# A change to a kernel

A Trainium2 kernel in Tile for eight cores. Each change is traced through the code before it is run; then its result is given, and at the end why.

## The inputs

From the reference program:

~~~python
kernel_name = 'mk_sandwich_d1_jaxref_r8_e3bcec'
~~~

The reference program's inputs, by name, type and shape, before any split over the cores:

~~~text
L0_attn_x: bfloat16 [8, 1024, 128]
L0_attn_W_in: bfloat16 [512, 128]
L0_attn_conv_w: bfloat16 [256, 4]
L0_attn_conv_b: bfloat16 [256]
L0_attn_W_x: bfloat16 [96, 256]
L0_attn_W_dt: bfloat16 [256, 64]
L0_attn_b_dt: bfloat16 [256]
L0_attn_A_log: bfloat16 [256, 16]
L0_attn_Dp: bfloat16 [256]
L0_attn_W_out: bfloat16 [128, 256]
L0_ffn_Wqkv: bfloat16 [384, 128]
L0_ffn_bqkv: bfloat16 [384]
L0_ffn_Wo: bfloat16 [128, 128]
L0_ffn_bo: bfloat16 [128]
L0_ffn_g1: bfloat16 [128]
L0_ffn_be1: bfloat16 [128]
L0_ffn_g2: bfloat16 [128]
L0_ffn_be2: bfloat16 [128]
L0_ffn_Wg: bfloat16 [8, 128]
L0_ffn_W1: bfloat16 [8, 128, 512]
L0_ffn_b1: bfloat16 [8, 512]
L0_ffn_W2: bfloat16 [8, 512, 128]
L0_ffn_b2: bfloat16 [8, 128]
~~~

## The kernel

This version passes the check below.

~~~python
from contextlib import ExitStack
import numpy as np
import concourse.bass as bass
import concourse.tile as tile
from concourse import mybir
F32 = mybir.dt.float32
F16 = mybir.dt.float16
BF16 = mybir.dt.bfloat16
I16 = mybir.dt.int16
ALU = mybir.AluOpType
AF = mybir.ActivationFunctionType
AX = mybir.AxisListType
PSUM = bass.MemoryType.PSUM
GROUP = [list(range(8))]
EPS = 1e-5
TS = [4, 3, 1]
OFF = [0, 4, 7]
NDIR = 2
BIG = 1e30
def input_shard_spec():
    return {"L0_attn_x": (("core_a", "core_b", "hbm"), None, None)}
def bc(ap, dim, n):
    shape = list(ap.shape)
    shape.insert(dim, n)
    return ap.unsqueeze(dim).broadcast_to(shape)
def kernel(tc, ins, outs):
    nc = tc.nc
    out = outs[0]
    I = {k.replace("L0_attn_", "a_").replace("L0_ffn_", "f_"): v for k, v in ins.items()}
    V, S_, G, TE, SY = nc.vector, nc.scalar, nc.gpsimd, nc.tensor, nc.sync
    eye = np.eye(128, dtype=np.float32)
    bfn = mybir.dt.np(BF16)
    m32 = np.where((np.arange(32)[:, None] % 4) == (np.arange(32)[None, :] % 4), 0.0, -BIG)
    neg = np.zeros((128, 8, 128), np.float32)
    for e in range(8):
        neg[e, e, :] = -BIG
    wts = np.tile(np.arange(8, 0, -1, dtype=np.float32)[None, :], (128, 1))
    cnp = np.concatenate([
        eye.astype(np.float16).view(np.int16),
        eye.astype(bfn).view(np.int16),
        np.tile(m32, (4, 1)).astype(bfn).view(np.int16),
        wts.astype(np.float16).view(np.int16),
    ], axis=1)
    const_d = nc.inline_tensor(np.ascontiguousarray(cnp), name="constpack")
    neg_d = nc.inline_tensor(np.ascontiguousarray(neg[:8].astype(bfn)), name="negpack")
    NCON = cnp.shape[1]
    bcd = nc.dram_tensor("bc_bounce", [2, 32, 512], F16)
    zdd = nc.dram_tensor("diag_bounce", [128, 64, 128], F16)
    evd = [nc.dram_tensor(f"gather{k}", [8, 128, T * 128], BF16) for k, T in enumerate(TS)]
    with ExitStack() as es:
        cst = es.enter_context(tc.tile_pool(name="cst", bufs=1))
        sp = es.enter_context(tc.tile_pool(name="sp", bufs=4))
        tl = es.enter_context(tc.tile_pool(name="tl", bufs=1))
        pst = es.enter_context(tc.tile_pool(name="pst", bufs=4, space=PSUM))
        psb = es.enter_context(tc.tile_pool(name="psb", bufs=2, space=PSUM))
        psy = es.enter_context(tc.tile_pool(name="psy", bufs=1, space=PSUM))
        es.enter_context(nc.allow_non_contiguous_dma(reason="small and diagonal transfers"))
        def PT(shape, dt=F32):
            return pst.tile(shape, dt, name="pt", tag="pt")
        xs = cst.tile([128, 8, 128], BF16, name="xs")
        for k, T in enumerate(TS):
            SY.dma_start(xs[:, OFF[k]:OFF[k] + T, :], I["a_x"][0, 128 * OFF[k]:128 * (OFF[k] + T), :].rearrange("(p t) c -> p t c", t=T))
        con = cst.tile([128, NCON], I16, name="con")
        S_.dma_start(con[:], const_d[:, :])
        ident = con[:, 0:128].bitcast(F16)
        identb = con[:, 128:256].bitcast(BF16)
        mask32 = con[:, 256:288].bitcast(BF16)
        wts8 = con[:, 288:296].bitcast(F16)
        win = cst.tile([128, 4, 128], BF16, name="win")
        S_.dma_start(win[:], I["a_W_in"].rearrange("(j p) c -> p j c", p=128))
        cw = cst.tile([128, 2, 4], BF16, name="cw")
        S_.dma_start(cw[:], I["a_conv_w"].rearrange("(j p) k -> p j k", p=128))
        vrow = cst.tile([43, 128], BF16, name="vrow")
        r0 = 0
        for nm, n in (("a_conv_b", 2), ("a_b_dt", 2), ("a_Dp", 2), ("f_bqkv", 3), ("f_g1", 1), ("f_be1", 1)):
            SY.dma_start(vrow[r0:r0 + n, :], I[nm].rearrange("(j p) -> j p", p=128))
            r0 += n
        SY.dma_start(vrow[11:43, :], I["f_b1"].rearrange("e (f t) -> (e t) f", t=4) if False else I["f_b1"].rearrange("e (t f) -> (e t) f", f=128))
        wx = cst.tile([96, 256], BF16, name="wx")
        S_.dma_start(wx[:], I["a_W_x"][:, :])
        wdt = cst.tile([128, 2, 64], BF16, name="wdt")
        S_.dma_start(wdt[:], I["a_W_dt"].rearrange("(j p) r -> p j r", p=128))
        alog = cst.tile([128, 2, 16], BF16, name="alog")
        S_.dma_start(alog[:], I["a_A_log"].rearrange("(j p) n -> p j n", p=128))
        zt = cst.tile([128, 2048], F16, name="zt")
        G.memset(zt[:].bitcast(F32), 0.0)
        SY.dma_start(zdd[:, :, :].rearrange("p a b -> p (a b)").rearrange("p (r f) -> p r f", r=4), bc(zt[:], 1, 4))
        wout = cst.tile([128, 256], BF16, name="wout")
        SY.dma_start(wout[:], I["a_W_out"][:, :])
        wqkv = cst.tile([128, 3, 128], BF16, name="wqkv")
        SY.dma_start(wqkv[:], I["f_Wqkv"].rearrange("(j p) c -> p j c", p=128))
        wo = cst.tile([128, 128], BF16, name="wo")
        SY.dma_start(wo[:], I["f_Wo"][:, :])
        borow = cst.tile([1, 128], BF16, name="borow")
        SY.dma_start(borow[:], I["f_bo"][:].unsqueeze(0))
        wg = cst.tile([8, 128], BF16, name="wg")
        SY.dma_start(wg[:], I["f_Wg"][:, :])
        b2 = cst.tile([8, 128], BF16, name="b2")
        SY.dma_start(b2[:], I["f_b2"][:, :])
        negs = cst.tile([8, 8, 128], BF16, name="negs")
        SY.dma_start(negs[:], neg_d[:, :, :])
        gb2 = cst.tile([128, 2, 128], BF16, name="gb2")
        for k, nm in enumerate(["f_g2", "f_be2"]):
            SY.dma_start(gb2[:, k, :], I[nm][:].unsqueeze(0).broadcast_to([128, 128]))
        epst = cst.tile([128, 1], F32, name="epst")
        V.memset(epst[:], EPS)
        onesr = cst.tile([1, 128], BF16, name="onesr")
        V.memset(onesr[:], 1.0)
        zrow = cst.tile([1, 512], BF16, name="zrow")
        V.memset(zrow[:], 0.0)
        junk = cst.tile([128, 128], F16, name="junk")
        def rstd(dst, src, scale=1.0):
            S_.activation(dst, src, AF.Ln, bias=epst[:, 0:1], scale=scale)
            S_.activation(dst, dst, AF.Exp, scale=-0.5)
        st0 = cst.tile([128, 8, 6], F32, name="st0")
        mv0 = cst.tile([128, 8, 2], F32, name="mv0")
        rs0 = cst.tile([128, 8], F32, name="rs0")
        x0 = cst.tile([128, 8, 128], F16, name="x0")
        for t in range(8):
            V.bn_stats(st0[:, t, :], xs[:, t, :])
        for t in range(8):
            V.bn_aggr(mv0[:, t, :], st0[:, t, :])
        rstd(rs0[:], mv0[:, :, 1])
        aneg = cst.tile([128, 2, 16], F32, name="aneg")
        S_.activation(aneg[:], alog[:], AF.Exp)
        nmean = cst.tile([128, 8], F32, name="nmean")
        for t in range(8):
            V.tensor_scalar(x0[:, t, :], xs[:, t, :], mv0[:, t, 0:1], rs0[:, t:t + 1], ALU.subtract, ALU.mult)
        V.tensor_scalar(nmean[:], mv0[:, :, 0], -1.0, None, ALU.mult)
        V.tensor_scalar(aneg[:], aneg[:], -1.0, None, ALU.mult)
        wkT = cst.tile([128, 2, 4, 128], F16, name="wkT")
        wzT = cst.tile([128, 2, 128], F16, name="wzT")
        wxT = cst.tile([128, 2, 32], F16, name="wxT")
        wdelT = cst.tile([128, 2, 256], F16, name="wdelT")
        cw32 = cst.tile([128, 2, 4], F32, name="cw32")
        G.tensor_copy(cw32[:], cw[:])
        wsc = cst.tile([128, 2, 4, 128], F16, name="wsc")
        for j in range(2):
            for k in range(4):
                G.tensor_scalar(wsc[:, j, k, :], win[:, j, :], cw32[:, j, k:k + 1], 0.0, ALU.mult, ALU.add)
        pk = PT([128, 2, 4, 128], F16)
        for j in range(2):
            for k in range(4):
                TE.transpose(pk[:, j, k, :], wsc[:, j, k, :], ident)
        V.tensor_copy(wkT[:], pk[:])
        pz = PT([128, 2, 128], BF16)
        for j in range(2):
            TE.transpose(pz[:, j, :], win[:, 2 + j, :], identb)
        S_.copy(wzT[:], pz[:])
        vec = cst.tile([128, 43], F32, name="vec")
        pv_ = PT([128, 44], BF16)
        TE.transpose(pv_[:, 0:43], vrow[:], identb[:43, :43])
        S_.copy(vec[:], pv_[:, 0:43])
        px = PT([128, 2, 96], BF16)
        for j in range(2):
            TE.transpose(px[:, j, :], wx[:, j * 128:(j + 1) * 128], identb[:96, :96])
        S_.copy(wxT[:], px[:, :, 64:96])
        pdt = PT([64, 2, 128], BF16)
        for j in range(2):
            TE.transpose(pdt[:, j, :], wdt[:, j, :], identb)
        wdtT = cst.tile([64, 256], BF16, name="wdtT")
        S_.copy(wdtT[:], pdt[:].rearrange("r j d -> r (j d)"))
        pdl = PT([128, 2, 256])
        for j in range(2):
            TE.matmul(pdl[:, j, :], wx[:64, j * 128:(j + 1) * 128], wdtT[:], start=True, stop=True)
        S_.copy(wdelT[:], pdl[:])
        xc16 = cst.tile([128, 2, 1024], F16, name="xc16")
        zs16 = cst.tile([128, 2, 1024], F16, name="zs16")
        delta = cst.tile([128, 2, 1024], F32, name="delta")
        u16 = cst.tile([128, 2, 1024], F16, name="u16")
        uT = cst.tile([128, 8, 256], F16, name="uT")
        x0T = cst.tile([128, 1032], F16, name="x0T")
        V.memset(x0T[:, 0:8], 0.0)
        pT = PT([128, 1024], F16)
        for t in range(8):
            TE.transpose(pT[:, t * 128:(t + 1) * 128], x0[:, t, :], ident)
        for k, T in enumerate(TS):
            b0 = 128 * OFF[k]
            V.tensor_copy(x0T[:, 8 + b0:8 + b0 + 128 * T].rearrange("c (p t) -> c t p", t=T),
                          pT[:, b0:b0 + 128 * T].rearrange("c (t p) -> c t p", t=T))
        for j in range(2):
            for hf in range(2):
                pm = PT([128, 512])
                for k in range(4):
                    o = 8 + hf * 512 - 3 + k
                    TE.matmul(pm[:], wkT[:, j, k, :], x0T[:, o:o + 512], start=(k == 0), stop=(k == 3))
                S_.activation(xc16[:, j, hf * 512:hf * 512 + 512], pm[:], AF.Silu, bias=vec[:, j:j + 1])
        bc16 = cst.tile([32, 2, 512], F16, name="bc16")
        for hf in range(2):
            pm = PT([32, 512])
            for j in range(2):
                TE.matmul(pm[:], wxT[:, j, :], xc16[:, j, hf * 512:hf * 512 + 512], start=(j == 0), stop=(j == 1))
            V.tensor_copy(bc16[:, hf, :], pm[:])
            SY.dma_start(bcd[hf], bc16[:, hf, :])
        for j in range(2):
            for hf in range(2):
                pm = PT([128, 512])
                TE.matmul(pm[:], wzT[:, j, :], x0T[:, 8 + hf * 512:8 + hf * 512 + 512], start=True, stop=True)
                S_.activation(zs16[:, j, hf * 512:hf * 512 + 512], pm[:], AF.Silu)
        for hf in range(2):
            for jo in range(2):
                sl = slice(hf * 512, hf * 512 + 512)
                pm = PT([128, 512])
                for j in range(2):
                    TE.matmul(pm[:], wdelT[:, j, jo * 128:(jo + 1) * 128], xc16[:, j, sl], start=(j == 0), stop=(j == 1))
                S_.activation(delta[:, jo, sl], pm[:], AF.Softplus, bias=vec[:, 2 + jo:3 + jo])
                V.tensor_tensor(u16[:, jo, sl], delta[:, jo, sl], xc16[:, jo, sl], ALU.mult)
            pu = PT([128, 4, 256], F16)
            for b in range(4):
                for j in range(2):
                    TE.transpose(pu[:, b, j * 128:(j + 1) * 128], u16[:, j, hf * 512 + b * 128:hf * 512 + (b + 1) * 128], ident)
            V.tensor_copy(uT[:, 4 * hf:4 * hf + 4, :], pu[:])
        cbc = [cst.tile([128, 16, 512], F16, name=f"cbc{h}") for h in range(2)]
        dgb = [cst.tile([128, 16, 4, 128], F16, name=f"dgb{h}") for h in range(2)]
        bbc = cst.tile([128, NDIR, 512], F16, name="bbc")
        SY.dma_start(bbc[:], bcd[0, 0:NDIR, :].unsqueeze(0).broadcast_to([128, NDIR, 512]))
        for hf in range(2):
            for q in range(4):
                SY.dma_start(cbc[hf][:, 4 * q:4 * q + 4, :], bcd[hf, 16 + 4 * q:20 + 4 * q, :].unsqueeze(0).broadcast_to([128, 4, 512]))
                n0 = max(4 * q, NDIR) if hf == 0 else 4 * q
                nn = 4 * q + 4 - n0
                zv = bass.AP(zdd, n0 * 4 * 128, [[4 * 128, nn], [128, 4], [64 * 128 + 1, 128], [1, 1]])
                SY.dma_start(zv, bc16[n0:n0 + nn, hf, :].rearrange("n (b p) -> n b p", p=128).unsqueeze(3))
                SY.dma_start(dgb[hf][:, n0:n0 + nn, :, :].rearrange("p a b c -> p (a b c)"),
                             zdd[:, 4 * n0:4 * (n0 + nn), :].rearrange("p a b -> p (a b)"))
        w1 = cst.tile([128, 8, 512], BF16, name="w1")
        SY.dma_start(w1[:], I["f_W1"].rearrange("e c f -> c e f"))
        w2 = cst.tile([128, 8, 4, 128], BF16, name="w2")
        SY.dma_start(w2[:], I["f_W2"].rearrange("e (t f) c -> f e t c", f=128))
        woutT = cst.tile([128, 2, 128], F16, name="woutT")
        wqkvT = cst.tile([128, 3, 128], F16, name="wqkvT")
        woT = cst.tile([128, 128], F16, name="woT")
        wgT = cst.tile([128, 8], F16, name="wgT")
        ddp = cst.tile([128, 2, 128], BF16, name="ddp")
        for j in range(2):
            G.tensor_scalar(ddp[:, j, :], identb, vec[:, 4 + j:5 + j], 0.0, ALU.mult, ALU.add)
        po = PT([128, 6, 128], BF16)
        for j in range(2):
            TE.transpose(po[:, j, :], wout[:, j * 128:(j + 1) * 128], identb)
        for j in range(3):
            TE.transpose(po[:, 2 + j, :], wqkv[:, j, :], identb)
        TE.transpose(po[:, 5, :], wo[:], identb)
        wsum = cst.tile([128, 3], F32, name="wsum")
        V.tensor_reduce(wsum[:, 0:2], po[:, 0:2, :], AX.X, ALU.add)
        V.tensor_reduce(wsum[:, 2:3], po[:, 5, :], AX.X, ALU.add)
        V.tensor_scalar(wsum[:], wsum[:], -1.0 / 128.0, None, ALU.mult)
        for j in range(2):
            S_.activation(woutT[:, j, :], po[:, j, :], AF.Identity, bias=wsum[:, j:j + 1])
        S_.activation(woT[:], po[:, 5, :], AF.Identity, bias=wsum[:, 2:3])
        qsc = float(1.0 / np.sqrt(32.0))
        S_.activation(wqkvT[:, 0, :], po[:, 2, :], AF.Copy, scale=qsc)
        S_.copy(wqkvT[:, 1:3, :], po[:, 3:5, :])
        qb = cst.tile([128, 1], F32, name="qb")
        V.tensor_scalar(qb[:], vec[:, 6:7], qsc, None, ALU.mult)
        pg = PT([128, 8], BF16)
        TE.transpose(pg[:], wg[:], identb[:8, :8])
        S_.copy(wgT[:], pg[:])
        bvc = cst.tile([128, 1], F16, name="bvc")
        V.tensor_copy(bvc[:], vec[:, 8:9])
        pbo = PT([1, 128])
        TE.matmul(pbo[:], bvc[:], woT[:], start=True, stop=True)
        bo32 = cst.tile([1, 128], F32, name="bo32")
        bos = cst.tile([1, 1], F32, name="bos")
        V.tensor_tensor(bo32[:], pbo[:], borow[:], ALU.add)
        V.tensor_reduce(bos[:], bo32[:], AX.X, ALU.add)
        V.tensor_scalar(bos[:], bos[:], -1.0 / 128.0, None, ALU.mult)
        bo16 = cst.tile([1, 128], F16, name="bo16")
        V.tensor_scalar(bo16[:], bo32[:], bos[:, 0:1], None, ALU.add)
        ones16 = cst.tile([1, 128], F16, name="ones16")
        V.memset(ones16[:], 1.0)
        hst = cst.tile([128, 16, 2], F16, name="hst")
        sb = [cst.tile([128, T, 2, 128], F16, name=f"sb{k}") for k, T in enumerate(TS)]
        rb = [cst.tile([128, T, 2, 128], F16, name=f"rb{k}") for k, T in enumerate(TS)]
        NCH = len(TS)
        cc = es.enter_context(tc.collective(replica_groups=GROUP, shared_outs=[r[:] for r in rb] + [e[:, :, :] for e in evd], sems=2 * NCH))
        ypt = {}
        def scan(k):
            T, o0 = TS[k], OFF[k]
            L = 128 * T
            l0 = 128 * o0
            hf = o0 // 4
            lo = l0 - 512 * hf
            yp = psy.tile([128, 2, 512], F32, name="yp", tag="yp")
            ypt[k] = yp
            for j in range(2):
                TE.matmul(yp[:, j, :L], ddp[:, j, :], xc16[:, j, l0:l0 + L], start=True, stop=False)
            for n in range(16):
                h = sp.tile([128, 2, 512], F16, name="h", tag="h")
                direct = hf == 0 and n < NDIR
                for j in range(2):
                    a = sp.tile([128, 512], F32, name="a", tag="a", bufs=8)
                    S_.activation(a[:, :L], delta[:, j, l0:l0 + L], AF.Exp, scale=aneg[:, j, n:n + 1])
                    if direct:
                        b = sp.tile([128, 512], F16, name="b", tag="b", bufs=2)
                        V.tensor_tensor(b[:, :L], u16[:, j, l0:l0 + L], bbc[:, n, lo:lo + L], ALU.mult)
                    else:
                        b = psb.tile([128, 512], F32, name="pb", tag="pb")
                        for i in range(T):
                            TE.matmul(b[:, 128 * i:128 * i + 128], uT[:, o0 + i, j * 128:(j + 1) * 128], dgb[hf][:, n, (o0 + i) % 4, :], start=True, stop=True)
                    init = 0.0 if k == 0 else hst[:, n, j:j + 1]
                    V.tensor_tensor_scan(h[:, j, :L], a[:, :L], b[:, :L], init, ALU.mult, ALU.add)
                if k + 1 < NCH:
                    S_.copy(hst[:, n, :], h[:, :, L - 1])
                ch = sp.tile([128, 2, 512], F16, name="ch", tag="ch")
                G.tensor_tensor(ch[:, :, :L], h[:, :, :L], bc(cbc[hf][:, n, lo:lo + L], 1, 2), ALU.mult)
                for j in range(2):
                    TE.matmul(yp[:, j, :L], ident, ch[:, j, :L], start=False, stop=(n == 15))
                yield
        def tail(k):
            T, o0 = TS[k], OFF[k]
            L = 128 * T
            l0 = 128 * o0
            yp = ypt[k]
            yz = tl.tile([128, 2, 4, 128], F16, name="yz", tag="yz")
            for j in range(2):
                V.tensor_tensor(yz[:, j, :T, :].rearrange("d t p -> d p t"), yp[:, j, :L].rearrange("d (p t) -> d p t", t=T),
                                zs16[:, j, l0:l0 + L].rearrange("d (p t) -> d p t", t=T), ALU.mult)
            pout = PT([128, 4, 128])
            for t in range(T):
                for j in range(2):
                    TE.matmul(pout[:, t, :], yz[:, j, t, :], woutT[:, j, :], start=(j == 0), stop=(j == 1))
            ss = tl.tile([128, 6, 4], F32, name="ss", tag="ss", bufs=2)
            for t in range(T):
                S_.activation(junk[:], pout[:, t, :], AF.Square, accum_out=ss[:, 0, t:t + 1])
            rstd(ss[:, 1, :T], ss[:, 0, :T], 1.0 / 128.0)
            for t in range(T):
                V.scalar_tensor_tensor(sb[k][:, t, 0, :], pout[:, t, :], ss[:, 1, t:t + 1], xs[:, o0 + t, :], ALU.mult, ALU.add)
            for t in range(T):
                S_.activation(junk[:], sb[k][:, t, 0, :], AF.Square, bias=nmean[:, o0 + t:o0 + t + 1], accum_out=ss[:, 2, t:t + 1])
            rstd(ss[:, 3, :T], ss[:, 2, :T], 1.0 / 128.0)
            for t in range(T):
                V.tensor_scalar(sb[k][:, t, 1, :], sb[k][:, t, 0, :], mv0[:, o0 + t, 0:1], ss[:, 3, t:t + 1], ALU.subtract, ALU.mult)
            inc = cc.remote_dma_broadcast_einops(rb[k][:].rearrange("p t w c -> p (t w c)"), sb[k][:].rearrange("p t w c -> p (t w c)"),
                                                 remote_sem=cc.sems[2 * k], rearrange="R (S g a) f -> S (g R a) f", sizes={"g": 4, "a": 4})
            cc.wait_inc(cc.sems[2 * k], inc, acquire=[rb[k][:]])
            yield
            r = rb[k]
            pT = PT([128, 512], F16)
            for t in range(T):
                TE.transpose(pT[:, t * 128:(t + 1) * 128], r[:, t, 1, :], ident)
            x2T = tl.tile([128, 512], F16, name="x2T", tag="x2T")
            V.tensor_copy(x2T[:, :L], pT[:, :L])
            qT = tl.tile([128, 512], F16, name="qT", tag="qT")
            kT = tl.tile([128, 512], F16, name="kT", tag="kT")
            vv = tl.tile([128, 4, 128], F16, name="vv", tag="vv")
            pq, pkk, pv = PT([128, 512]), PT([128, 512]), PT([128, 4, 128])
            TE.matmul(pq[:, :L], wqkvT[:, 0, :], x2T[:, :L], start=True, stop=True)
            TE.matmul(pkk[:, :L], wqkvT[:, 1, :], x2T[:, :L], start=True, stop=True)
            S_.activation(qT[:, :L], pq[:, :L], AF.Identity, bias=qb[:, 0:1])
            V.tensor_scalar(kT[:, :L], pkk[:, :L], vec[:, 7:8], None, ALU.add)
            for t in range(T):
                TE.matmul(pv[:, t, :], x2T[:, t * 128:(t + 1) * 128], wqkvT[:, 2, :], start=True, stop=True)
            S_.copy(vv[:, :T, :], pv[:, :T, :])
            yield
            Sp = [PT([128, 4, 32]) for h in range(4)]
            for h in range(4):
                TE.matmul(Sp[h][:, :T, :], identb, bc(mask32, 1, T), start=True, stop=False, skip_group_check=True)
                for t in range(T):
                    for g in range(4):
                        c0 = t * 128 + 32 * g
                        TE.matmul(Sp[h][32 * g:32 * g + 32, t, :], qT[32 * h:32 * h + 32, c0:c0 + 32], kT[32 * h:32 * h + 32, c0:c0 + 32],
                                  start=False, stop=True, tile_position=(32 * h, 32 * g), skip_group_check=True)
            mx = tl.tile([128, 4, 4], F32, name="mx", tag="mx")
            sm = tl.tile([128, 4, 4], F32, name="sm", tag="sm")
            Sx = tl.tile([128, 4, 4, 32], F32, name="Sx", tag="Sx")
            E16 = tl.tile([128, 4, 4, 32], F16, name="E16", tag="E16")
            P16 = tl.tile([128, 4, 4, 32], F16, name="P16", tag="P16")
            PTr = tl.tile([128, 4, 4, 32], F16, name="PTr", tag="PTr")
            for h in range(4):
                V.tensor_reduce(mx[:, h, :T], Sp[h][:, :T, :], AX.X, ALU.max)
                V.tensor_tensor(Sx[:, h, :T, :], Sp[h][:, :T, :], bc(mx[:, h, :T], 2, 32), ALU.subtract)
            yield
            S_.activation(E16[:, :, :T, :], Sx[:, :, :T, :], AF.Exp)
            V.tensor_reduce(sm[:, :, :T], E16[:, :, :T, :], AX.X, ALU.add)
            V.reciprocal(sm[:, :, :T], sm[:, :, :T])
            V.tensor_tensor(P16[:, :, :T, :], E16[:, :, :T, :], bc(sm[:, :, :T], 3, 32), ALU.mult)
            V.transpose(PTr[:, :, :T, :], P16[:, :, :T, :])
            O = [PT([128, 4, 32]) for g in range(4)]
            oT = tl.tile([128, 4, 4, 32], F16, name="oT", tag="oT")
            for g in range(4):
                for t in range(T):
                    for h in range(4):
                        TE.matmul(O[g][32 * h:32 * h + 32, t, :], vv[32 * g:32 * g + 32, t, 32 * h:32 * h + 32], PTr[32 * g:32 * g + 32, h, t, :],
                                  start=True, stop=True, tile_position=(32 * g, 32 * h), skip_group_check=True)
                S_.copy(oT[:, :T, g, :], O[g][:, :T, :])
            yield
            py = PT([128, 4, 128])
            for t in range(T):
                TE.matmul(py[:, t, :], oT[:, t, :, :], woT[:], start=True, stop=False)
                TE.matmul(py[:, t, :], ones16[:], bo16[:], start=False, stop=False)
                TE.matmul(py[:, t, :], x2T[:, t * 128:(t + 1) * 128], ident, start=False, stop=True)
            for t in range(T):
                S_.activation(junk[:], py[:, t, :], AF.Square, accum_out=ss[:, 4, t:t + 1])
            rstd(ss[:, 5, :T], ss[:, 4, :T], 1.0 / 128.0)
            yn = tl.tile([128, 4, 128], F16, name="yn", tag="yn")
            for t in range(T):
                S_.activation(yn[:, t, :], py[:, t, :], AF.Copy, scale=ss[:, 5, t:t + 1])
            pyT = PT([128, 512], F16)
            for t in range(T):
                TE.transpose(pyT[:, t * 128:(t + 1) * 128], yn[:, t, :], ident)
            yT = tl.tile([128, 512], F16, name="yT", tag="yT")
            V.tensor_scalar(yT[:, :L], pyT[:, :L], vec[:, 9:10], vec[:, 10:11], ALU.mult, ALU.add)
            yield
            lg = PT([128, 4, 8])
            for t in range(T):
                TE.matmul(lg[:, t, :], yT[:, t * 128:(t + 1) * 128], wgT[:], start=True, stop=True)
            m1 = tl.tile([128, 4], F32, name="m1", tag="m1")
            mk = tl.tile([128, 4, 8], F32, name="mk", tag="mk")
            mkb = tl.tile([128, 4, 8], BF16, name="mkb", tag="mkb")
            V.tensor_reduce(m1[:, :T], lg[:, :T, :], AX.X, ALU.max)
            V.tensor_tensor(mk[:, :T, :], lg[:, :T, :], bc(m1[:, :T], 2, 8), ALU.is_equal)
            V.tensor_tensor(mk[:, :T, :], mk[:, :T, :], bc(wts8, 1, T), ALU.mult)
            V.tensor_reduce(m1[:, :T], mk[:, :T, :], AX.X, ALU.max)
            V.tensor_tensor(mkb[:, :T, :], mk[:, :T, :], bc(m1[:, :T], 2, 8), ALU.is_equal)
            pmk = PT([8, 512], BF16)
            for t in range(T):
                TE.transpose(pmk[:, t * 128:(t + 1) * 128], mkb[:, t, :], identb)
            mT = tl.tile([8, 512], BF16, name="mT", tag="mT")
            nmT = tl.tile([8, 512], BF16, name="nmT", tag="nmT")
            V.tensor_copy(mT[:, :L], pmk[:, :L])
            V.tensor_scalar(nmT[:, :L], pmk[:, :L], -1.0, 1.0, ALU.mult, ALU.add)
            yield
            acc = PT([128, 4, 128])
            TE.matmul(acc[:, :T, :], onesr[:], zrow[:, :L], start=True, stop=False, skip_group_check=True)
            for t in range(T):
                TE.matmul(acc[:, t, :], yT[:, t * 128:(t + 1) * 128], ident, start=False, stop=False, skip_group_check=True)
                TE.matmul(acc[:, t, :], mT[:, t * 128:(t + 1) * 128], b2[:], start=False, stop=False, skip_group_check=True)
            last = k == NCH - 1
            for e in range(8):
                for f in range(4):
                    ph = PT([128, 512])
                    TE.matmul(ph[:, :L], w1[:, e, f * 128:(f + 1) * 128], yT[:, :L], start=True, stop=False)
                    TE.matmul(ph[:, :L], negs[:, e, :], nmT[:, :L], start=False, stop=True)
                    h16 = tl.tile([128, 512], F16, name="h16", tag="h16", bufs=4)
                    bcol = vec[:, 11 + 4 * e + f:12 + 4 * e + f]
                    if last and f % 2 == 1:
                        V.tensor_scalar(h16[:, :L], ph[:, :L], bcol, 0.0, ALU.add, ALU.max)
                    else:
                        S_.activation(h16[:, :L], ph[:, :L], AF.Relu, bias=bcol)
                    for t in range(T):
                        TE.matmul(acc[:, t, :], h16[:, t * 128:(t + 1) * 128], w2[:, e, f, :], start=False, stop=(e == 7 and f == 3), skip_group_check=True)
                yield
            st = tl.tile([128, 4, 6], F32, name="st", tag="st")
            mv = tl.tile([128, 4, 2], F32, name="mv", tag="mv")
            rs = tl.tile([128, 4], F32, name="rs", tag="rs")
            z = tl.tile([128, 4, 128], F16, name="z", tag="z")
            for t in range(T):
                V.bn_stats(st[:, t, :], acc[:, t, :])
            for t in range(T):
                V.bn_aggr(mv[:, t, :], st[:, t, :])
            rstd(rs[:, :T], mv[:, :T, 1])
            for t in range(T):
                V.tensor_scalar(z[:, t, :], acc[:, t, :], mv[:, t, 0:1], rs[:, t:t + 1], ALU.subtract, ALU.mult)
            V.tensor_tensor(z[:, :T, :], z[:, :T, :], bc(gb2[:, 0, :], 1, T), ALU.mult)
            V.tensor_tensor(z[:, :T, :], z[:, :T, :], bc(gb2[:, 1, :], 1, T), ALU.add)
            for t in range(T):
                V.bn_stats(st[:, t, :], z[:, t, :])
            for t in range(T):
                V.bn_aggr(mv[:, t, :], st[:, t, :])
            rstd(rs[:, :T], mv[:, :T, 1])
            fin = tl.tile([128, 4, 128], BF16, name="fin", tag="fin", bufs=2)
            for t in range(T):
                V.tensor_scalar(z[:, t, :], z[:, t, :], mv[:, t, 0:1], rs[:, t:t + 1], ALU.subtract, ALU.mult)
            V.tensor_tensor(fin[:, :T, :], z[:, :T, :], r[:, :, 0, :], ALU.add)
            inc = cc.remote_dma_broadcast_einops(evd[k][:, :, :], fin[:, :T, :].rearrange("p t c -> p (t c)"),
                                                 remote_sem=cc.sems[2 * k + 1], repeat="R p f -> S R p f")
            cc.wait_inc(cc.sems[2 * k + 1], inc, acquire=[evd[k][:, :, :]])
            for s in range(8):
                SY.dma_start(out[s, l0:l0 + L, :].rearrange("(R g x) c -> R g (x c)", R=8, g=4),
                             evd[k][:, :, :].rearrange("R (g s a) f -> s R g (a f)", g=4, a=4)[s])
            yield
        tails = []
        def step_tails():
            for tg in list(tails):
                try:
                    next(tg)
                except StopIteration:
                    tails.remove(tg)
        for k in range(NCH):
            for _ in scan(k):
                step_tails()
            tails.append(tail(k))
        while tails:
            step_tails()
~~~

## The check

Each version is built for the chip and then run in the instruction-level simulator with its race detector on. The run must end, and the outputs must be finite and agree with the reference within bounds. A version can fail by a data race, a semaphore race, a deadlock, NaN or inf, wrong values, a read of memory that it has not written, or a refusal by the build. The simulator fills memory that was never written with NaN and refuses most reads of bytes that still belong to an earlier tile. Tile gives a tile its slot at its first write; tiles of one tag take their slots in the order in which the code first writes them, while other ready work may be reordered; a deadlock over slots is found when the kernel is built.

## Change 1, to the kernel above

~~~diff
--- before.py
+++ after.py
@@ -42,7 +42,7 @@
         wts.astype(np.float16).view(np.int16),
     ], axis=1)
     const_d = nc.inline_tensor(np.ascontiguousarray(cnp), name="constpack")
-    neg_d = nc.inline_tensor(np.ascontiguousarray(neg[:8].astype(bfn)), name="negpack")
+    neg_d = nc.inline_tensor(np.ascontiguousarray(neg.astype(bfn)), name="negpack")
     NCON = cnp.shape[1]
     bcd = nc.dram_tensor("bc_bounce", [2, 32, 512], F16)
     zdd = nc.dram_tensor("diag_bounce", [128, 64, 128], F16)
@@ -97,8 +97,11 @@
         SY.dma_start(wg[:], I["f_Wg"][:, :])
         b2 = cst.tile([8, 128], BF16, name="b2")
         SY.dma_start(b2[:], I["f_b2"][:, :])
-        negs = cst.tile([8, 8, 128], BF16, name="negs")
+        negs = cst.tile([128, 8, 128], BF16, name="negs")
         SY.dma_start(negs[:], neg_d[:, :, :])
+        nmTs = [cst.tile([128, 512], BF16, name=f"nmT{i}") for i in range(2)]
+        for i in range(2):
+            G.memset(nmTs[i][:], 0.0)
         gb2 = cst.tile([128, 2, 128], BF16, name="gb2")
         for k, nm in enumerate(["f_g2", "f_be2"]):
             SY.dma_start(gb2[:, k, :], I[nm][:].unsqueeze(0).broadcast_to([128, 128]))
@@ -110,8 +113,9 @@
         V.memset(zrow[:], 0.0)
         junk = cst.tile([128, 128], F16, name="junk")
         def rstd(dst, src, scale=1.0):
-            S_.activation(dst, src, AF.Ln, bias=epst[:, 0:1], scale=scale)
-            S_.activation(dst, dst, AF.Exp, scale=-0.5)
+            G.tensor_scalar(dst, src, EPS / scale, -0.5, ALU.add, ALU.pow)
+            if scale != 1.0:
+                G.tensor_scalar(dst, dst, float(scale ** -0.5), None, ALU.mult)
         st0 = cst.tile([128, 8, 6], F32, name="st0")
         mv0 = cst.tile([128, 8, 2], F32, name="mv0")
         rs0 = cst.tile([128, 8], F32, name="rs0")
@@ -300,7 +304,7 @@
                     init = 0.0 if k == 0 else hst[:, n, j:j + 1]
                     V.tensor_tensor_scan(h[:, j, :L], a[:, :L], b[:, :L], init, ALU.mult, ALU.add)
                 if k + 1 < NCH:
-                    S_.copy(hst[:, n, :], h[:, :, L - 1])
+                    G.tensor_copy(hst[:, n, :], h[:, :, L - 1])
                 ch = sp.tile([128, 2, 512], F16, name="ch", tag="ch")
                 G.tensor_tensor(ch[:, :, :L], h[:, :, :L], bc(cbc[hf][:, n, lo:lo + L], 1, 2), ALU.mult)
                 for j in range(2):
@@ -416,9 +420,9 @@
             for t in range(T):
                 TE.transpose(pmk[:, t * 128:(t + 1) * 128], mkb[:, t, :], identb)
             mT = tl.tile([8, 512], BF16, name="mT", tag="mT")
-            nmT = tl.tile([8, 512], BF16, name="nmT", tag="nmT")
+            nmT = nmTs[k % 2]
             V.tensor_copy(mT[:, :L], pmk[:, :L])
-            V.tensor_scalar(nmT[:, :L], pmk[:, :L], -1.0, 1.0, ALU.mult, ALU.add)
+            V.tensor_scalar(nmT[0:8, :L], pmk[:, :L], -1.0, 1.0, ALU.mult, ALU.add)
             yield
             acc = PT([128, 4, 128])
             TE.matmul(acc[:, :T, :], onesr[:], zrow[:, :L], start=True, stop=False, skip_group_check=True)
~~~

### Trace

1. The hunks, in order.
 - `neg_d` now holds all 128 rows of `neg`, shape [128, 8, 128], in place of 8 rows.
 - `negs` goes from 8 to 128 partitions. Two `cst` tiles `nmT0` and `nmT1`, [128, 512] BF16, are zeroed by `G.memset`.
 - `rstd` moves from two ScalarE activations (Ln, Exp) to one or two GpSimd `tensor_scalar` operations.
 - The `hst` copy moves from ScalarE to GpSimd.
 - `nmT` is no longer a `tl` tile. It is `nmTs[k % 2]`, and its VectorE write covers partitions 0:8.

2. The constant. `neg = np.zeros((128, 8, 128))` and the loop sets only `neg[e, e, :]` for e in 0..7, so rows 8..127 are zero. `SY.dma_start(negs[:], neg_d[:, :, :])` moves [128, 8, 128] into [128, 8, 128], so the shapes match and every partition of `negs` is written before TensorE reads it.

3. The widened matmul. `TE.matmul(ph[:, :L], negs[:, e, :], nmT[:, :L], ...)` now contracts over K = 128: stationary [128, 128], moving [128, L], output [128, L] with L = 512, 384 or 128, which is at most one bank. Does it read unwritten bytes on partitions 8..127? `G.memset(nmTs[i][:], 0.0)` writes all 128 partitions and all 512 columns of both tiles. The added products are 0 × 0, finite. Rows 0..7 keep `1 - mask`, so expert e still adds -1e30 for tokens outside it and 0 for its own. The sum equals the old one, and the group still runs start on `w1`, stop on `negs`.

4. The order of writers of `nmT`. GpSimd zeroes it at the head; VectorE later writes `nmT[0:8, :L]`; TensorE reads all partitions. All go through the one tile, so Tile records write after write on rows 0..7, read after write against the memset on rows 8..127, and read after write against VectorE. Nothing else writes rows 8..127.

5. Does sharing across chunks clobber anything? k = 0 uses `nmT0`, k = 1 `nmT1`, k = 2 `nmT0` again. Tail 0 is appended after scan 0 and is stepped once for each of the 16 yields of scan 1 and 16 of scan 2. It has 7 yields through the `nmT` step, 8 in the expert loop and one at the end, so it has run out in program order before tail 2 exists. Tail 2's write at L = 128 therefore follows tail 0's 32 reads, and Tile adds the write-after-read wait. Tail 2 reads only columns 0:128, the ones it wrote in rows 0..7. There is no pool slot to rotate, since each name has its own `cst` slot, in the manner of `cbc0` and `cbc1`.

6. Space, in bytes per partition.
 - `cst` without `nmTs`: two `cbc` and two `dgb` tiles 65,536; `w1`, `w2` 16,384; `delta` 8,192; `xc16`, `zs16`, `u16`, `uT`, `zt` 20,480; `sb` and `rb` 8,192; the rest about 29,700. About 148,460 in all.
 - `sp`: `h` 8,192, `a` 16,384, `b` 2,048, `ch` 8,192, total 34,816.
 - `tl` without `nmT`: about 23,230.
 - `nmTs`: 2,048.

 The sum is about 208,560. The Trainium skill's SBUF page gives 224 KiB less 16 KiB of scratch, about 208 KiB, so about 4,300 remain. `negs` grows nothing, because the allocator reserves a tile's bytes on all partitions. Net growth is 1,024 bytes (2,048 less the removed `nmT`). It fits.

7. `rstd` by algebra. The old value is (scale·src + EPS)^-0.5. The new one is (src + EPS/scale)^-0.5, multiplied by scale^-0.5 when scale differs from 1. For scale = 1/128, EPS/scale = 0.00128 and scale^-0.5 = 11.314; (128)^0.5 · (src + 0.00128)^-0.5 = ((src + 0.00128)/128)^-0.5, which is the old value. For scale = 1 the second operation is skipped and the first is already exact. The order "add then pow" matches op0 and op1.

8. Can the base of the power be zero or negative? The sources are variances from `bn_aggr` or sums of squares in `ss`, all nonnegative, with at least 1e-5 added. No NaN arises.

9. Is GpSimd allowed these operands? The calls take `mv0[:, :, 1]`, `ss[:, 0, :T]`, `ss[:, 2, :T]`, `ss[:, 4, :T]` and `mv[:, :T, 1]`. All live in `cst` or `tl`, SBUF pools, so the PSUM ban does not bite. The destinations `rs0`, `ss`, `rs` are FP32 SBUF with shapes matching their sources. The single-operation form with `None` is the shape VectorE uses for `nmean`. Whether GpSimd's `tensor_scalar` takes `ALU.pow` the Trainium skill does not say; the printed lines hold nothing against it, and this remains the residual risk.

10. Pool neighbours. The second `tensor_scalar` reads `dst` written by the first. The Trainium skill's GPSIMD page warns that a Pool instruction reading partitions a different core wrote needs a semaphore; here each core reads its own 16 partitions, and Tile tracks the tile access as well. Consumers on VectorE and ScalarE (`x0`, `yn`, `z`) depend on `dst` through the same tiles.

11. The `hst` copy. `G.tensor_copy(hst[:, n, :], h[:, :, L - 1])` reads [128, 2] F16 in SBUF, written by the two scans, and writes [128, 2]. The multiply after it on GpSimd only reads `h`, and `ch` is another tile. Scan k + 1 reads `hst[:, n, j:j + 1]` on VectorE after the tracked write; its GpSimd rewrite for the same n follows that scan through `h`. The release of an `h` slot now waits on two GpSimd readers rather than one each on two engines.

12. Does GpSimd become part of a cycle? `rstd` in a tail waits on ScalarE or VectorE work of that tail; the scan multiply waits on VectorE scans. Neither waits on a later GpSimd instruction in program order, and the first-write order of every tag is unchanged. Every core runs the same program, and `sb` still precedes its broadcast through data edges, so no core waits on a send that a later receipt must free.

13. Weighing. Shapes, values, ordering and space close. The riskiest new access is TensorE's read of `nmT` rows 8..127, closed by `G.memset(nmTs[i][:], 0.0)` over the full tile. The only open point is the builder's view of `pow` on GpSimd. The forecast is that the version passes.

Verdict before the run: it passes the check (chance of passing: 85 in 100).

### Result

The version was refused by the build.

~~~text
AssertionError: tensor_scalar on nc.gpsimd: op0=add and op1=pow must each be one of bypass, add, subtract, mult, max, min, is_equal, is_gt, is_ge, is_le, is_lt, the Pool engine's TENSOR_SCALAR op set (neuron-cc: NCC_IXCG966 "Instruction engine check failed (Pool)"; a bit-vector op pair is a Vector-engine-only form there, NCC_IBIR766). not_equal and the bit-vector ops run on nc.vector.tensor_scalar; divide, pow, mod and abs_max on neither engine's tensor_scalar
~~~

## Trying a fix

The message refuses `op0=add` with `op1=pow` on `nc.gpsimd`. Only one call has that pair: `G.tensor_scalar(dst, src, EPS / scale, -0.5, ALU.add, ALU.pow)`, which change 1 put into `rstd`. The first call of `rstd`, on `rs0`, already reaches it. The message adds that `pow` runs on neither engine's `tensor_scalar`, so writing `V` for `G` would be refused too. Step 9 left this point open. A repair has to supply (scale·src + EPS)^-0.5 from operations that exist; none of the operations permitted in Pool's `tensor_scalar` is a root or a power. The printed Ln and Exp activations supply it, with no new rounding or tile. The `mult` by `scale ** -0.5` must go with the power, since Ln takes `scale` itself. No other printed line uses `pow`; the `hst`, `negs` and `nmTs` hunks stay.

~~~diff
--- before.py
+++ after.py
@@ -114,7 +114,6 @@
         junk = cst.tile([128, 128], F16, name="junk")
         def rstd(dst, src, scale=1.0):
-            G.tensor_scalar(dst, src, EPS / scale, -0.5, ALU.add, ALU.pow)
-            if scale != 1.0:
-                G.tensor_scalar(dst, dst, float(scale ** -0.5), None, ALU.mult)
+            S_.activation(dst, src, AF.Ln, bias=epst[:, 0:1], scale=scale)
+            S_.activation(dst, dst, AF.Exp, scale=-0.5)
         st0 = cst.tile([128, 8, 6], F32, name="st0")
         mv0 = cst.tile([128, 8, 2], F32, name="mv0")
~~~

Both activations stood in the passing version with the same operands, so the refused pair is gone and every `rstd` value is the earlier one. The patch adds no tile, so the space stays near 208,560 of about 212,800 bytes. What remains untested is the rest of change 1: the full-height `negs` and `nmTs`, whose added rows are zero and written, and the GpSimd copy into `hst`, ordered through its tiles. A second fault there looks unlikely. Chance of passing: 91 in 100.

The patched version passed the check.

The run confirms that with `rstd` back on `AF.Ln` and `AF.Exp` the build accepts the kernel and the outputs agree; the patched version was not run on a chip. The patch cures the fault for the check and adds no order. It gives up the whole `rstd` hunk, so that work returns to ScalarE. The `negs`, `nmTs` and `hst` hunks passed together, and none was tested alone.

## Why change 1 failed

The rule that decides the case comes from the message: both ops of a `tensor_scalar` must belong to the set that its engine accepts, whatever the operands and their values. Before the change `rstd` issued no `tensor_scalar`. Its power was an `AF.Ln` activation followed by an `AF.Exp` with `scale=-0.5`, so the rule never applied to it, and the kernel's other `tensor_scalar` calls keep to ops that the build accepts.

On a chip. The build refuses this version, so no program exists and nothing reaches a chip.

The trace in hindsight. Step 9 reached the right line and let it through. It wrote that "the printed lines hold nothing against it" and kept `ALU.pow` as residual risk, treating the absence of a printed objection as near-permission. Every `G.tensor_scalar` in the version before the change uses `ALU.mult, ALU.add`, and no `tensor_scalar` on either engine uses `pow`. That made `pow` an untested op and the one new ALU op in the diff, so it deserved far more weight than a chance of passing of 85 left it. Steps 7 and 8 proved the algebra of an instruction whose legality was still open.

Step 5 miscounts. Before the `nmT` write a tail yields five times: after the send, `vv`, `Sx`, `oT` and `yT`. The yield after the write is the sixth, not the seventh. Six, eight and one make 15 yields, so the sixteenth step of scan 1 removes tail 0 from `tails`, and scan 2 does not step it as step 5 says. Tail 0 still ends well before tail 2 starts, and that finding stands. The patched version keeps the sharing of `nmTs` and passes.

To carry over. When a change moves arithmetic to GpSimd's `tensor_scalar`, check each ALU op against the set the Pool instruction accepts before checking values; `pow` is refused there, and on VectorE's `tensor_scalar` too.
